# A change to a kernel

A Trainium2 kernel in raw Bass. Each change is traced through the code before it is run; then its result is given, and at the end why.

## The inputs

From the reference program:

~~~python
kernel_name = 'mk_cond_resid_d4_seqx_r2_d5ba03'
~~~

The reference program's inputs, by name, type and shape:

~~~text
x: float32 [32, 128, 512]
cond_256: float32 [32, 128]
mask_SxS_bk1: bool [128, 128]
L0_cond_Wqkv: float32 [1536, 512]
L0_cond_bqkv: float32 [1536]
L0_cond_Wout: float32 [512, 512]
L0_cond_bout: float32 [512]
L0_cond_Wc1: float32 [512, 640]
L0_cond_bc1: float32 [512]
L0_cond_Wc2: float32 [16, 512]
L0_cond_bc2: float32 [16]
L0_cond_We1: float32 [512, 128]
L0_cond_be1: float32 [512]
L0_cond_We2: float32 [512, 512]
L0_cond_be2: float32 [512]
L0_cond_ln_g: float32 [512]
L0_cond_ln_b: float32 [512]
L1_cond_Wq: float32 [512, 512]
L1_cond_Wk: float32 [512, 512]
L1_cond_Wv: float32 [512, 512]
L1_cond_Wo: float32 [512, 512]
L1_cond_rms_scale: float32 [512]
L1_cond_Wc: float32 [1024, 128]
L1_cond_bc: float32 [1024]
L2_cond_Wq: float32 [512, 512]
L2_cond_Wk: float32 [512, 512]
L2_cond_Wv: float32 [512, 512]
L2_cond_Wo: float32 [512, 512]
L2_cond_g1w: float32 [512, 128]
L2_cond_g1b: float32 [512]
L2_cond_b1w: float32 [512, 128]
L2_cond_b1b: float32 [512]
L2_cond_g2w: float32 [512, 128]
L2_cond_g2b: float32 [512]
L2_cond_b2w: float32 [512, 128]
L2_cond_b2b: float32 [512]
L2_cond_gate_w: float32 [2048, 512]
L2_cond_hid_w: float32 [2048, 512]
L2_cond_out_w: float32 [512, 2048]
L3_cond_q_right: float32 [4, 128]
L3_cond_spectral_gate: float32 [1, 1, 1, 128]
~~~

## The kernel

This version passes the check below. Parts that the changes do not touch are left out, as marked.

~~~python
from contextlib import ExitStack
import numpy as np
import concourse.bass as bass
from concourse import mybir
ALU = mybir.AluOpType
ACT = mybir.ActivationFunctionType
F32 = mybir.dt.float32
F32R = mybir.dt.float32r
F16 = mybir.dt.float16
BF16 = mybir.dt.bfloat16
AX_X = mybir.AxisListType.X
P = 128
B = 32
E = 512
CH = E // P
H = 16
HD = E // H
VW = HD + 2
T = 256
NB = T // P
G = B // NB
UNITS = NB * CH
# ... lines 23 to 25 left out
FG = B * P // FT
SWEEPS = 2
HC = HID // P // SWEEPS
# ... lines 29 to 31 left out
MASKED = -1e30
TURNED = 4
# ... lines 34 to 48 left out
class Splitter:
    def __init__(self, nc, hold, tag, loads, stage, there=0, staged=0):
        self.nc, self.loads, self.stage, self.there, self.staged = nc, loads, stage, there, staged
        self.stage_of = [n % len(stage) for n in range(len(loads))]
        self.before = [[m for m in range(there, n) if self.stage_of[m] == self.stage_of[n]] for n in range(len(loads))]
        self.loaded = [held(nc, hold, f"{tag}_w_loaded{n}") for n in range(len(stage))]
        self.high_done = held(nc, hold, f"{tag}_w_high")
        self.low_done = held(nc, hold, f"{tag}_w_low")
    def tile(self, n):
        return self.stage[self.stage_of[n]][:, 0:self.loads[n][0].shape[1]]
    def ready(self, n):
        return n + 1 - self.there
    def load(self, sp, n):
        if self.before[n]:
            sp.wait_ge(self.low_done, self.ready(self.before[n][-1]))
        sp.dma_start(self.tile(n), self.loads[n][0]).then_inc(self.loaded[self.stage_of[n]], 16)
    def high(self, act, n):
        if n >= self.staged:
            act.wait_ge(self.loaded[self.stage_of[n]], 16 * (len([m for m in self.before[n] if m >= self.staged]) + 1))
        self.nc.scalar.activation(self.loads[n][1], self.tile(n), ACT.Copy).then_inc(self.high_done, 1)
    def low(self, dve, n):
        _, high, low = self.loads[n]
        dve.wait_ge(self.high_done, self.ready(n))
        self.nc.vector.tensor_tensor(low, self.tile(n), f32(high), ALU.subtract).then_inc(self.low_done, 1)
def flat3(t):
    return t[:].rearrange("p c e -> p (c e)")
def prepare(nc, hold, k, a, weights, ahead, x_split):
    with ExitStack() as ctx:
        def sb(name, shape, dt=F32):
            return ctx.enter_context(nc.sbuf_tensor("prep_" + name, shape, dt))
        def sem(name):
            return held(nc, hold, "prep_" + name)
        w_c1c = sb("w_c1c", [P, E])
        w_e1 = sb("w_e1", [P, E])
        w_e2 = sb("w_e2", [P, CH, E])
        w_c = sb("w_c", [P, 2 * E])
        w_gb = sb("w_gb", [P, 4, E])
        pe_t = sb("pe_t", [P, CH, P])
        col = {n: k["packed"][n] for n in ("bc1", "be1", "bc", "rms", "g1b", "b1b", "g2b", "b2b")}
        cond, qr, gate = (k["packed"][n] for n in ("cond_t", "qr_t", "gate_t"))
        w_c2 = k["packed"]["L0_c2"].rearrange("p (c h) -> p c h", c=CH)
        row_pack = sb("row_pack", [B, 3 * E])
        rows = {n: row_pack[:, m * E:(m + 1) * E] for m, n in enumerate(("be2", "ln_g", "ln_b"))}
        mask8 = sb("mask8", [P, P], mybir.dt.uint8)
        maskf = sb("maskf", [P, P])
        ones_f = sb("ones_f", [P, P])
        silu_c = sb("silu_c", [P, B])
        relu1 = sb("relu1", [P, CH, B])
        fp = sb("fp", [B, E])
        fp_t = sb("fp_t", [P, CH, B])
        sq = sb("sq", [P, E])
        s1 = sb("s1", [P, 8])
        fa = sb("fa", [B, P])
        sc1 = sb("sc1", [P, CH, B])
        lq = sb("lq", [P, 4])
        rq = sb("rq", [P, 4])
        lm = sb("lm", [P, 16])
# ... lines 106 to 114 stand in the diff
        silu_done, squares_done, variance_done, fp_normed, fp_turned, logits_shifted, field_scaled = (
# ... lines 116 to 138 stand in the diff
                nc.gpsimd.memset(t[:], 1.0 if t is k["v1"] else 0.0)
# ... lines 140 to 150 stand in the diff
            pe.wait_ge(e2_loaded, 16)
            pe.wait_ge(relu_done, 1)
# ... lines 153 to 195 stand in the diff
            def done(ins):
                count[0] += 1
                ins.then_inc(dve_step, 1)
                dve.wait_ge(dve_step, count[0])
            nc.vector.memset(k["ones"][:], 1.0)
# ... lines 201 to 229 stand in the diff
            done(nc.vector.tensor_scalar(rq[:], qr[:], s1[:, 7:8], gate[:, 0:1], ALU.mult, ALU.mult))
            sl = [[1, -1, -1, -1], [1, 1, -1, 1], [1, 1, 1, -1], [1, -1, 1, 1]]
            il = [[0, 1, 2, 3], [1, 0, 3, 2], [2, 3, 0, 1], [3, 2, 1, 0]]
            sr = [[1, 1, 1, 1], [-1, 1, -1, 1], [-1, 1, 1, -1], [-1, -1, 1, 1]]
            for i in range(4):
# ... lines 235 to 241 stand in the diff
            done(nc.vector.tensor_scalar(s1[0:B, 0:1], s1[0:B, 0:1], -1.0 / E, None, ALU.mult))
            done(nc.vector.tensor_scalar(fp[:], fp[:], s1[0:B, 0:1], None, ALU.add))
            done(nc.vector.tensor_tensor(sq[0:B, :], fp[:], fp[:], ALU.mult))
            done(nc.vector.tensor_reduce(s1[0:B, 1:2], sq[0:B, :], AX_X, ALU.add))
            nc.vector.tensor_scalar(s1[0:B, 1:2], s1[0:B, 1:2], 1.0 / E, 1e-5, ALU.mult, ALU.add).then_inc(variance_done, 1)
            dve.wait_ge(deviation_done, 1)
# ... lines 248 to 291 stand in the diff
    with ExitStack() as ctx:
        def sb(name, shape, dt=F32):
            return ctx.enter_context(nc.sbuf_tensor(f"att_{name}", shape, dt))
        def sem(name):
            return held(nc, hold, f"att_{name}")
        def bank(name):
            return ctx.enter_context(nc.psum_tensor(f"att_{name}", [P, 512], F32))
        xf = sb("xf", [P, CH, T])
        xh, xl = hh[:, :, 0:T], hl[:, :, 0:T]
        xres = sb("xres", [P, CH, T])
        qh, ql = sb("qh", [P, CH, T], F32R), sb("ql", [P, CH, T], F32R)
        kh, kl = sb("kh", [P, CH, T], F32R), sb("kl", [P, CH, T], F32R)
        v1, v2, v3 = k["v1"], k["v2"], k["v3"]
        vf = sb("vf", [P, NB, E])
        vr = sb("vr", [P, NB, E])
        shifted = sb("shifted", [P, 2, 4, P])
        top = sb("top", [P, 2, 4])
        pq = sb("pq", [P, 2, 2, 4, P], F16)
        pt = sb("pt", [P, TURNED, 2, 4, P], F16)
        rz = sb("rz", [P, 2, 8])
        of = sb("of", [P, NB, E])
        oth, otl = sb("oth", [P, CH, T], F32R), sb("otl", [P, CH, T], F32R)
        tf = sb("tf", [P, 2, 2, T])
        th, tl = sb("th", [P, CH, T], F32R), sb("tl", [P, CH, T], F32R)
        tb = sb("tb", [P, CH, NB])
        fd = sb("fd", [P, NB])
        cz, ce, cc, c8, cf = (sb(n, [P, NB * H]) for n in ("cz", "ce", "cc", "c8", "cf"))
        part_h, part_l = sb("part_h", [P, CH // 2 * E], F32R), sb("part_l", [P, CH // 2 * E], F32R)
        gt, bt = ([sb(f"{n}{m}", [P, CH, NB]) for m in range(2)] for n in ("gt", "bt"))
        eps, root = sb("eps", [P, 1]), sb("root", [P, 1])
        with ExitStack() as first_layer:
            wh["c"], wl["c"] = (first_layer.enter_context(nc.sbuf_tensor(f"att_wc{part}", [P, CH, E], F32R)) for part in "hl")
# ... lines 324 to 326 left out
        halves = [slice(0, CH // 2), slice(CH // 2, CH)]
        SPLIT_AT = {0: (0, 1), 7: (2, 3), 8: (4, 5), 10: (6, 7)}
        loads = [(a["L0_" + n][:, m * CH // 2 * E:(m + 1) * CH // 2 * E], flat3(wh[n][:, part]), flat3(wl[n][:, part]))
                 for n in "ckqo" for m, part in enumerate(halves)]
        ws = Splitter(nc, hold, "att", loads, [spare[0][:], spare[1][:], vr[:].rearrange("p b e -> p (b e)")], staged=2)
# ... lines 332 to 336 left out
        def columns(w, m):
            return w[:, :, m * E // 2:(m + 1) * E // 2]
        bank_a = [bank("bank_a0"), bank("bank_a1")]
        bank_s = ctx.enter_context(nc.psum_tensor("att_bank_s", [P, 4, 512], F32))[:, :, 0:NB * P]
        bank_o = bank("bank_o")
        bank_b = bank("bank_b")
        x_loaded, x_high, x_split, x_normed = sem("x_loaded"), sem("x_high"), sem("x_split"), sem("x_normed")
        res_loaded, spare_loaded, res_ready = sem("res_loaded"), sem("spare_loaded"), sem("res_ready")
        a_full, a_free = [sem("a_full0"), sem("a_full1")], [sem("a_free0"), sem("a_free1")]
        k_high, q_high = sem("k_high"), sem("q_high")
        turned, turn_begun = [sem(f"turned{n}") for n in range(TURNED)], sem("turn_begun")
        load_begun, end_begun = sem("load_begun"), sem("end_begun")
        piece_loaded, piece_high, piece_low, piece_stored = (sem("piece_" + n) for n in ("loaded", "high", "low", "stored"))
        first_loaded, first_high, first_low = [sem("first_loaded0"), sem("first_loaded1")], sem("first_high"), sem("first_low")
        new_weights = {at: sem("new_w" + at[0] + str(at[1])) for at in PIECES}
        v_first, v_rest, v_second, v_split = sem("v_first"), sem("v_rest"), sem("v_second"), sem("v_split")
        t_high, t_split, tb_ready = sem("t_high"), sem("t_split"), sem("tb_ready")
        coh_sum, coh_z, coh_e, coh_step, fd_ready = sem("coh_sum"), sem("coh_z"), sem("coh_e"), sem("coh_step"), sem("fd_ready")
        s_full, top_ready, shift_done, exp_done = sem("s_full"), sem("top_ready"), sem("shift_done"), sem("exp_done")
        p_high, p_low = sem("p_high"), sem("p_low")
        pv_done, rz_step, o_free = sem("pv_done"), sem("rz_step"), sem("o_free")
        b_full, b_free, ot_high = sem("b_full"), sem("b_free"), sem("ot_high")
        sq_ready, sum_step = sem("sq_ready"), sem("sum_step")
        norm_step, eps_set, y_ready = [sem("norm_step0"), sem("norm_step1")], sem("eps_set"), sem("y_ready")
# ... lines 361 to 383 left out
        def pieces_of(i):
# ... lines 385 to 389 left out
            pieces, at = [], 0
# ... lines 391 to 397 left out
        def a_turn(p, fill):
# ... lines 399 to 402 left out
            early = values_first(j)
# ... lines 404 to 416 left out
        def readable(pieces, slot):
            early = ended(pieces, slot - 1) if 1 <= slot <= UNITS else []
# ... lines 419 to 476 left out
        def _(sp):
            def move(dram, n, tile, out, done):
                d = dram[bass.ds(n - ALL if beyond(n) else local(n), 1)].rearrange("g p c t -> (g p) c t")
                sp.dma_start(d if out else tile, tile if out else d).then_inc(done, 16)
            def load(n):
                if beyond(n):
                    sp.wait_ge(stored, 16 * (2 * G + n - ALL + 1))
                if isinstance(n, int) and n == 2 * G + 1:
                    sp.wait_ge(x_split, 2 * G)
# ... lines 486 to 488 left out
                elif positive(n) and not (isinstance(n, int) and n == 2 * G):
                    sp.wait_ge(x_split, n)
# ... lines 491 to 512 left out
            sp.sem_inc(x_loaded, 16)
            sp.sem_inc(x_high, 1)
            sp.sem_inc(x_split, 1)
# ... lines 516 to 537 left out
            def swap(i, u):
                for layer in (1, 2):
                    at = i - G * layer if isinstance(i, int) else None
# ... lines 541 to 559 left out
            def body(i):
# ... lines 561 to 580 left out
                if isinstance(i, int) and i == ALL - 2:
                    for n, d in enumerate((a["gate_w"], a["hid_w"])):
                        sp.dma_start(spare[n][:], d[:, 0:2].rearrange("p n c e -> p (n c e)")).then_inc(first_loaded[n], 16)
# ... lines 584 to 588 left out
        def _(pe):
# ... lines 590 to 593 left out
            def project(p, fill, part):
                kind, m = fill
                bk, n = a_turn(p, fill)
                if part == 0:
                    if positive(n):
                        pe.wait_ge(a_free[bk], n)
                    if isinstance(p, int) and p == 0 and m == 0 and kind in "ckq":
                        pe.wait_ge(ws.low_done, 2 * "ckq".index(kind) + 2)
# ... lines 602 to 610 left out
                if kind == "v":
                    for c in (2 * part, 2 * part + 1):
                        mm = mm3(bank_a[bk][:], xh[:, c, m * P:(m + 1) * P], xl[:, c, m * P:(m + 1) * P], wh["v"][:, c, :], wl["v"][:, c, :],
                                 first=(c == 0), last=(c == CH - 1))
                else:
                    o = 2 * m + part
                    x_h, x_l = (oth, otl) if kind == "o" else (xh, xl)
                    for c in range(CH):
                        mm = mm3(bank_a[bk][:, part * T:(part + 1) * T], wh[kind][:, c, o * P:(o + 1) * P], wl[kind][:, c, o * P:(o + 1) * P],
# ... lines 620 to 622 left out
            def scores(i, c):
# ... lines 624 to 633 left out
                for b in range(NB):
                    at = slice(b * P, (b + 1) * P)
                    for step, (q_t, k_t) in enumerate(((qh, kh), (qh, kl), (ql, kh))):
                        for h in range(4):
                            rows = slice(HD * h, HD * (h + 1))
                            mm = nc.tensor.matmul(bank_s[:, h, at], q_t[rows, c, at], k_t[rows, c, at], start=step == 0 and not masked,
                                                  stop=step == 2 and (b == NB - 1 or not masked))
                mm.then_inc(s_full, 1)
            def weigh_values(i, u):
# ... lines 643 to 649 left out
                for h in range(4):
                    o = ((u % 2) * 4 + h) * VW
                    passes = [(part, v) for part, values in ((0, (v1, v2, v3)), (1, (v1, v2))) for v in values]
                    for n, (part, v) in enumerate(passes):
                        mm = nc.tensor.matmul(bank_o[:, o:o + VW], pt[:, u % TURNED, part, h, :], v[:, b, 4 * c + h, :], start=(n == 0), stop=(n == len(passes) - 1))
                mm.then_inc(pv_done, 1)
            def coherence(i, b):
# ... lines 657 to 663 left out
                for c in range(CH):
                    mm = nc.tensor.matmul(both[:, 0:H], tl[:, c, b * P:(b + 1) * P], k["wc2"][:, c, 0:H], start=False, stop=(c == CH - 1), skip_group_check=True)
                if b == NB - 1:
                    mm.then_inc(b_full, 1)
            def sum_values(i, m):
                pe.wait_ge(b_free, b_turn(i, f"vsum{m}"))
                for b in range(NB):
                    out = bank_b[:, b * 256:(b + 1) * 256].rearrange("p (h d) -> p h d", h=8)
                    for n, v in enumerate((v1, v2, v3)):
                        mm = nc.tensor.matmul(out, k["ones_b"][:], v[:, b, 8 * m:8 * m + 8, 0:HD], start=(n == 0), stop=(n == 2))
                mm.then_inc(b_full, 1)
            def turn_output(g, m):
# ... lines 676 to 678 left out
                for c in range(2):
                    for b in range(NB):
                        o = 2 * m + c
                        mm = nc.tensor.transpose(bank_b[:, c * T + b * P:c * T + (b + 1) * P], of[:, b, o * P:(o + 1) * P], k["ident"][:])
                mm.then_inc(b_full, 1)
            def norm_sums(i):
                pe.wait_ge(b_free, b_turn(i, "norm"))
                for kind, n in norms(i):
                    pe.wait_ge(sum_step, 2 * (norm_turn(kind, n) + 1))
                    mm = nc.tensor.matmul(bank_b[:, kind * T:(kind + 1) * T], k["ones"][:], quarter[kind], start=True, stop=True)
# ... lines 689 to 732 left out
        def _(act):
            def read_fill(p, fill):
# ... lines 735 to 753 left out
                src = bank_a[bk][:].rearrange("p (c t) -> p c t", c=2)
                if kind == "c":
# ... lines 756 to 759 left out
                    for c in range(2):
                        for b in range(NB):
                            last = nc.scalar.activation(tf[:, m, c, b * P:(b + 1) * P], src[:, c, b * P:(b + 1) * P], ACT.Tanh, bias=tb[:, 2 * m + c, b:b + 1])
# ... lines 763 to 769 left out
                dst = (kh if kind == "k" else qh)
                if positive(UNITS * p):
                    act.wait_ge(s_full, PAIRS * (p - 1) + 2 * (m + 1))
                if layer == 0:
                    cols = k["bk"] if kind == "k" else k["bq"]
                    for c in range(2):
                        last = nc.scalar.activation(dst[:, 2 * m + c, :], src[:, c, :], ACT.Identity, bias=cols[:, 2 * m + c:2 * m + c + 1])
                else:
                    last = nc.scalar.activation(dst[:, 2 * m:2 * m + 2, :], src, ACT.Copy)
# ... lines 779 to 801 left out
            def deviations(i):
                act.wait_ge(b_full, b_turn(i, "norm") + 1)
                for kind, n in norms(i):
                    if positive(2 * local(n)):
                        act.wait_ge(norm_step[kind], 2 * local(n))
                    last = nc.scalar.activation(sd[kind], bank_b[:, kind * T:(kind + 1) * T], ACT.Sqrt, bias=eps[:, 0:1], scale=1.0 / E)
# ... lines 808 to 891 left out
        def _(dve):
# ... lines 893 to 961 left out
                    nc.vector.scalar_tensor_tensor(out=dst, in0=src[:, :, :, 0:HD], scalar=k["any_key"][:, 0:1], in1=scale,
                                                   op0=ALU.mult, op1=ALU.mult).then_inc(o_free, 1)
                else:
                    nc.vector.tensor_tensor(dst, src[:, :, :, 0:HD], scale, ALU.mult).then_inc(o_free, 1)
            def add_field(i, m):
# ... lines 967 to 969 left out
                for b in range(NB):
                    part = of[:, b, m * 256:(m + 1) * 256]
                    last = nc.vector.scalar_tensor_tensor(out=part, in0=bank_b[:, b * 256:(b + 1) * 256], scalar=fd[:, b:b + 1], in1=part, op0=ALU.mult, op1=ALU.add)
# ... lines 973 to 982 left out
            def norm_gains(kind, n):
# ... lines 984 to 986 left out
                at = bass.ds(NB * (n - ALL if beyond(n) else local(n)), NB)
# ... lines 988 to 992 left out
            def norm_scale(kind, n):
                tile, src = ((af, af), (xf[:], landing(n)))[kind]
# ... lines 995 to 998 left out
            def norm_add(n, m):
# ... lines 1000 to 1002 left out
                for c in (2 * m, 2 * m + 1):
                    for b in range(NB):
                        o = slice(b * P, (b + 1) * P)
                        last = nc.vector.scalar_tensor_tensor(out=residual(n)[:, c, o], in0=af[:, c, o], scalar=gt[0][:, c, b:b + 1], in1=residual(n)[:, c, o],
# ... lines 1007 to 1016 left out
            nc.vector.tensor_copy(tb[:], k["tanh_bias"][:, :, 0:NB]).then_inc(tb_ready, 1)
# ... lines 1018 to 1098 left out
                        nc.vector.tensor_copy(tb[:], k["tanh_bias"][:, :, bass.ds(NB * (i + 1), NB)]).then_inc(tb_ready, 1)
# ... lines 1100 to 1112 left out
        def _(pool):
            def low_x(n):
                pool.wait_ge(x_high, n + 1)
                high, low = operands(n)
# ... lines 1117 to 1129 left out
            def norm_end(n):
                pool.wait_ge(norm_step[1], 2 * local(n) + 2)
                pool.sem_inc(end_begun, 1)
                for c in range(CH):
                    for b in range(NB):
                        part = xf[:, c, b * P:(b + 1) * P]
                        last = nc.gpsimd.tensor_scalar(part, part, gt[1][:, c, b:b + 1], bt[1][:, c, b:b + 1], ALU.mult, ALU.add)
# ... lines 1137 to 1159 left out
def gated_mlp(nc, hold, k, x_in, layer_in, partial, x_out, w_gate, w_hid, w_out, wg, wu, hh_first, hl_first, last_stored):
    tag = "mlp"
    groups = SWEEPS * FG
    with ExitStack() as ctx:
        def sb(name, shape, dt=F32):
            return ctx.enter_context(nc.sbuf_tensor(f"{tag}_{name}", shape, dt))
        def sem(name):
            return held(nc, hold, f"{tag}_{name}")
        def bank(name):
            return ctx.enter_context(nc.psum_tensor(f"{tag}_{name}", [P, FT], F32))
        wo = [sb("woh", [P, HC, E], F32R), sb("wol", [P, HC, E], F32R)]
        loads = []
        for n in range(0, SWEEPS * HC, 2):
            at = n % HC
# ... lines 1174 to 1182 left out
        ws = Splitter(nc, hold, tag, loads, [sb(f"stage{n}", [P, 2 * E]) for n in range(2)] +
# ... lines 1184 to 1193 left out
        x_loaded, res_loaded, stored = sem("x_loaded"), sem("res_loaded"), sem("stored")
        layer_loaded, res_added = sem("layer_loaded"), sem("res_added")
        sq_ready, sum_step, sd_ready, norm_step, h_high, h_low = (sem(n) for n in ("sq_ready", "sum_step", "sd_ready", "norm_step", "h_high", "h_low"))
        turn_full, silu_done, prod_done, a_high, a_low, down_done = (sem(n) for n in ("turn_full", "silu_done", "prod_done", "a_high", "a_low", "down_done"))
        y_read, mix_step, eps_set, h_ready = sem("y_read"), sem("mix_step"), sem("eps_set"), sem("h_ready")
# ... lines 1199 to 1246 left out
        def _(sp):
            def move(n, dram, tile, out, done):
                for g in range(FT // T):
                    d = dram[bass.ds((FT // T) * n + g, 1)].rearrange("g p c t -> (g p) c t")
                    t = tile[:, :, g * T:(g + 1) * T]
                    sp.dma_start(d if out else t, t if out else d).then_inc(done, 16)
# ... lines 1253 to 1255 left out
            def body(j, odd):
# ... lines 1257 to 1280 left out
                elif second(j):
                    sp.wait_ge(mix_step, 4 * CH * (j - FG))
                    move(index(j - 1), x_out, ot, True, stored)
            iterate(sp, body)
            for i in range(CH):
                if i < CH - 1:
                    sp.wait_ge(mix_step, 4 * CH * (FG - 1) + 2 * (CH - 1) + i + 1)
# ... lines 1288 to 1293 left out
        def _(pe):
# ... lines 1295 to 1301 left out
            def down(j, c):
                pe.wait_ge(a_low, HC * j + c + 1)
                if isinstance(j, int) and j in (0, FG):
                    pe.wait_ge(ws.low_done, ws.ready((per_sweep if j else 0) + 3 * (c // 2) + 2))
# ... lines 1306 to 1308 left out
                for o in range(CH):
                    mm = mm3(bank_y[o][:], [w[:, c, o * P:(o + 1) * P] for w in wo], ah[:, c % 2, :], al[:, c % 2, :], c == 0, c == HC - 1)
                    if isinstance(j, int) and j == groups - 1 and c == HC - 1 and o < CH - 1:
                        mm.then_inc(sum_done, 1)
                mm.then_inc(down_done, 1)
            def body(j, odd):
                if positive(j):
                    pe.wait_ge(h_low, CH * j)
                for c in range(HC):
# ... lines 1318 to 1322 left out
                    if isinstance(j, int) and j in (0, FG) and j + c > 1:
                        pe.wait_ge(ws.low_done, ws.ready((per_sweep if j else 0) + 3 * (c // 2) + 1))
                    for w, bk in ((wg, bank_g[b]), (wu, bank_u[b])):
                        for e in range(CH):
                            mm = mm3(bk[:], [t[:, c, e, :] for t in w], hh[odd][:, e, :], hl[odd][:, e, :], e == 0, e == CH - 1)
                    mm.then_inc(turn_full, 1)
# ... lines 1329 to 1335 left out
        def _(act):
            def squares(n):
                act.wait_ge(x_loaded, 32 * n)
# ... lines 1339 to 1342 left out
            def deviation(n, b, count):
# ... lines 1344 to 1346 left out
                nc.scalar.activation(sd[:], bank_g[b][:], ACT.Sqrt, bias=eps[:, 0:1], scale=1.0 / E).then_inc(sd_ready, 1)
            def high_h(n, e, odd):
# ... lines 1349 to 1351 left out
                nc.scalar.activation(hh[odd][:, e, :], xf[:, e, :], ACT.Copy).then_inc(h_high, 1)
            act.wait_ge(eps_set, 1)
            ws.high(act, 2)
            def body(j, odd):
                first = isinstance(j, int) and j == 0
                for c in range(HC):
# ... lines 1358 to 1364 left out
                    nc.scalar.activation(sg[:, c % 2, :], bank_g[par(odd, pos(j, c))][:], ACT.Silu).then_inc(silu_done, 1)
# ... lines 1366 to 1370 left out
                    nc.scalar.activation(ah[:, c % 2, :], act_t[:, c % 2, :], ACT.Copy).then_inc(a_high, 1)
# ... lines 1372 to 1385 left out
            for i in range(CH):
                nc.scalar.activation(ot[:, i, :], yt[:, 0, :], ACT.Copy, scale=k["mix"][:, 4 * i:4 * i + 1]).then_inc(row_begun, 1)
            for m, t in enumerate(last_row, 1):
                act.wait_ge(y_read, CH * (groups - 1) + m + 1)
                nc.scalar.activation(t, yt[:, m, :], ACT.Copy, scale=k["mix"][:, 4 * i + m:4 * i + m + 1]).then_inc(row_begun, 1)
        @block.vector
        def _(dve):
            def norm_start(n):
                dve.wait_ge(sd_ready, n)
                nc.vector.tensor_copy(gt[:], k["g2"][:, :, bass.ds((FT // P) * index(n), FT // P)])
                nc.vector.tensor_copy(bt[:], k["b2"][:, :, bass.ds((FT // P) * index(n), FT // P)])
                nc.vector.reciprocal(rs[:], sd[:]).then_inc(norm_step, 1)
            def norm(n, e):
                dve.wait_ge(norm_step, (1 + CH) * (n - 1) + 1)
                nc.vector.tensor_tensor(xf[:, e, :], xf[:, e, :], rs[:], ALU.mult).then_inc(norm_step, 1)
                dve.wait_ge(norm_step, (1 + CH) * (n - 1) + e + 2)
                for b in range(FT // P):
                    part = xf[:, e, b * P:(b + 1) * P]
                    last = nc.vector.tensor_scalar(part, part, gt[:, e, b:b + 1], bt[:, e, b:b + 1], ALU.mult, ALU.add)
                last.then_inc(h_ready, 1)
# ... lines 1406 to 1408 left out
            def add_squares(n):
                dve.wait_ge(sq_ready, n)
                nc.vector.tensor_tensor(half[:], half[:], sqb[:], ALU.add).then_inc(sum_step, 1)
                dve.wait_ge(sum_step, 2 * n - 1)
                nc.vector.tensor_tensor(quarter[:], half[:, 0, :], half[:, 1, :], ALU.add).then_inc(sum_step, 1)
            def mix_row(n, i):
                at = 4 * CH * (n - FG) + 4 * i
                if i == 0:
                    dve.wait_ge(stored, 32 * n)
                nc.vector.tensor_scalar(ot[:, i, :], yt[:, 0, :], k["mix"][:, 4 * i:4 * i + 1], None, ALU.mult).then_inc(mix_step, 1)
                for m in range(1, 4):
                    dve.wait_ge(mix_step, at + m)
                    nc.vector.scalar_tensor_tensor(out=ot[:, i, :], in0=yt[:, m, :], scalar=k["mix"][:, 4 * i + m:4 * i + m + 1], in1=ot[:, i, :],
                                                   op0=ALU.mult, op1=ALU.add).then_inc(mix_step, 1)
            def read_sums(j, sweep):
# ... lines 1424 to 1428 left out
                for o in range(CH):
                    nc.vector.tensor_tensor((yt if sweep else res)[:, o, :], bank_y[o][:], res[:, o, :], ALU.add).then_inc(y_read, 1)
# ... lines 1431 to 1434 left out
            def body(j, odd):
                first = isinstance(j, int) and j == 0
                for c in range(HC):
# ... lines 1438 to 1443 left out
                    dve.wait_ge(silu_done, n + 1)
                    if positive(n - 1):
                        dve.wait_ge(a_low, n - 1)
                    nc.vector.tensor_tensor(act_t[:, c % 2, :], bank_u[par(odd, pos(j, c))][:], sg[:, c % 2, :], ALU.mult).then_inc(prod_done, 1)
# ... lines 1448 to 1464 left out
            at = 4 * CH * (FG - 1)
            for m in range(CH):
# ... lines 1467 to 1470 left out
                nc.vector.tensor_tensor(yt[:, m, :], bank_y[m][:], res[:, m, :], ALU.add).then_inc(y_read, 1)
# ... lines 1472 to 1474 left out
                for i in range(CH - 1):
                    if m == 1:
                        dve.wait_ge(row_begun, i + 1)
                    else:
                        dve.wait_ge(mix_step, at + (m - 2) * (CH - 1) + i + 1)
                    nc.vector.scalar_tensor_tensor(out=ot[:, i, :], in0=yt[:, m, :], scalar=k["mix"][:, 4 * i + m:4 * i + m + 1], in1=ot[:, i, :],
                                                   op0=ALU.mult, op1=ALU.add).then_inc(mix_step, 1)
        @block.gpsimd
        def _(pool):
            def body(j, odd):
                for c in range(HC):
                    n = HC * j + c
                    if c == 5 and not second(j):
                        pool.wait_ge(res_loaded, 32 * (j + 1))
                        pool.wait_ge(layer_loaded, 32 * (j + 1))
                        nc.gpsimd.tensor_tensor(res[:], res[:], yt[:], ALU.add).then_inc(res_added, 1)
# ... lines 1491 to 1493 left out
            for m, t in enumerate(last_row):
# ... lines 1495 to 1497 left out
                nc.gpsimd.tensor_tensor(ot[:, CH - 1, :], ot[:, CH - 1, :], t, ALU.add).then_inc(row_done, 1)
def build(nc, a, out):
    scratch = [nc.dram_tensor(f"resid{n}", (G, P, CH, T), F32, kind="Internal").ap() for n in range(4)]
    split = [nc.dram_tensor(f"split_{n}", (16, P, CH // 2 * E), F32, kind="Internal").ap() for n in "hl"]
    with ExitStack() as ctx:
        def keep(name, shape, dt=F32):
            return ctx.enter_context(nc.sbuf_tensor("keep_" + name, shape, dt))
        k = {n: keep(n, [P, CH, B]) for n in ("tanh_bias", "gain", "shift", "g1", "b1", "g2", "b2")}
        k["pack"] = keep("pack", [P, sum(PACKED.values())])
        starts = np.cumsum([0] + list(PACKED.values()))
        k["packed"] = {n: k["pack"][:, int(o):int(o) + w] for (n, w), o in zip(PACKED.items(), starts)}
        k |= {n: k["packed"][n] for n in ("bq", "bk", "bout")}
        k["ident"] = k["packed"]["eye"]
        k["bias_rows"] = keep("bias_rows", [P, E + NB * H])
        k["bv"], k["bc2"] = k["bias_rows"][:, 0:E], k["bias_rows"][:, E:]
        k["field"] = keep("field", [P, B])
        k["mix"] = keep("mix", [P, 16])
        k["any_key"] = keep("any_key", [P, 1])
        k["lift"] = keep("lift", [P, 1])
        k["ones"] = keep("ones", [P, P])
        k["ident_b"], k["mask"] = (keep(n, [P, P], BF16) for n in ("ident_b", "mask"))
        k["ones_b"] = keep("ones_b", [P, P], BF16)
        def phase(make, *args):
            hold = []
            make(nc, hold, k, *args)
            nc.clear_and_free_semaphores(hold)
            with nc.Block():
                pass
        w_gate, w_up = ([keep(f"w{n}{part}", [P, 2, CH, E], F32R) for part in "hl"] for n in ("gate", "up"))
        hh, hl = keep("hh", [P, CH, FT], F32R), keep("hl", [P, CH, FT], F32R)
        wh, wl = ({n: t[:, at] for t, names in ((w_gate[part], "kq"), (w_up[part], "vo")) for at, n in enumerate(names)} for part in range(2))
        def chunks(t):
            return t[:].rearrange("p a c e -> p (a c e)").rearrange("p (n c e) -> p n c e", n=HC, c=CH)
        with ExitStack() as actx:
            def shared(name, shape, dt):
                return actx.enter_context(nc.sbuf_tensor("keep_" + name, shape, dt))
            for n in ("v1", "v2", "v3"):
# ... lines 1535 to 1541 stand in the diff
            phase(attention, [a["x"], scratch[0], scratch[1]], scratch[0:3], wh, wl, a, *split, hh, hl, xin, spare, att_stored)
        phase(gated_mlp, scratch[2], scratch[1], scratch[3], out, a["gate_w"], a["hid_w"], a["out_w"], [chunks(t) for t in w_gate],
              [chunks(t) for t in w_up], hh, hl, att_stored)
def kernel(**inputs):
    import numpy as _np
    import concourse.bacc as _bacc
    from concourse import mybir as _mybir
    from concourse.bass_utils import run_bass_kernel_spmd as _run
    def cols(w):
        w = _np.asarray(w).T
        return w.reshape(w.shape[0] // P, P, w.shape[1]).transpose(1, 0, 2)
    def flat(w):
        w = cols(w)
        return w.reshape(P, -1)
    def by_chunk(v):
        return _np.asarray(v).reshape(-1, P).T
    g = {n.replace("_cond", ""): _np.asarray(v) for n, v in inputs.items()}
    arrays = {}
    arrays["x"] = g["x"].reshape(G, T, CH, P).transpose(0, 3, 2, 1)
    small = {"cond_t": g["cond_256"].T}
    arrays["mask"] = g["mask_SxS_bk1"]
    wqkv = g["L0_Wqkv"].reshape(3, E, E)
    bqkv = g["L0_bqkv"].reshape(3, E)
    for n, w in zip("qkvoc", (wqkv[0], wqkv[1], wqkv[2], g["L0_Wout"], g["L0_Wc1"][:, 0:E])):
        arrays["L0_" + n] = flat(w)
    small["L0_c2"] = flat(g["L0_Wc2"])
    arrays["w_next"] = _np.stack([cols(g[f"{layer}_W{n}"])[:, :, m * E // 2:(m + 1) * E // 2].reshape(P, -1) for layer in ("L1", "L2")
                                  for n, m in (("k", 0), ("q", 0), ("v", 0), ("v", 1), ("k", 1), ("q", 1), ("o", 0), ("o", 1))])
    arrays["w_c1c"] = g["L0_Wc1"][:, E:].T
    arrays["w_e1"] = g["L0_We1"].T
    arrays["w_e2"] = cols(g["L0_We2"])
    arrays["w_c"] = g["L1_Wc"].T
    arrays["w_gb"] = _np.stack([g[f"L2_{n}w"].T for n in ("g1", "b1", "g2", "b2")], axis=1)
    inv = _np.float32(10000.0) ** _np.repeat(_np.arange(0, E, 2, dtype=_np.float32) / _np.float32(E), 2)
    code = _np.sin(_np.arange(P, dtype=_np.float32)[:, None] / inv[None, :])
    arrays["pe_t"] = cols(code.astype(_np.float32))
    small["eye"] = _np.eye(P, dtype=_np.float32)
    small["bq"], small["bk"] = by_chunk(bqkv[0]), by_chunk(bqkv[1])
    small["bout"] = by_chunk(g["L0_bout"])
    arrays["bias_rows"] = _np.concatenate([bqkv[2]] + [g["L0_bc2"]] * NB)
    for n, v in (("bc1", "L0_bc1"), ("be1", "L0_be1"), ("bc", "L1_bc"), ("rms", "L1_rms_scale"), ("g1b", "L2_g1b"),
                 ("b1b", "L2_b1b"), ("g2b", "L2_g2b"), ("b2b", "L2_b2b")):
        small[n] = by_chunk(g[v])
    arrays["row_pack"] = _np.concatenate([g["L0_be2"], g["L0_ln_g"], g["L0_ln_b"]])
# ... lines 1586 to 1588 left out
    small["qr_t"] = g["L3_q_right"].T
    small["gate_t"] = g["L3_spectral_gate"].reshape(1, P).T
    arrays["pack"] = _np.concatenate([small[n] for n in PACKED], axis=1)
# ... lines 1592 to 1599 left out
~~~

## The check

Each version is built for the chip and then run in the instruction-level simulator with its race detector on. The run must end, and the outputs must be finite and agree with the reference within bounds. A version can fail by a data race, a semaphore race, a deadlock, NaN or inf, wrong values, a read of memory that it has not written, or a refusal by the build. The simulator fills memory that was never written with NaN and refuses most reads of bytes that still belong to an earlier tile.

## Change 1, to the kernel above

~~~diff
--- before.py
+++ after.py
@@ -106,9 +106,12 @@
         rm = sb("rm", [P, 16])
         tq = sb("tq", [P, 4])
         ps = [ctx.enter_context(nc.psum_tensor(f"prep_ps{n}", [P, 512], F32)) for n in range(8)]
-        ws = Splitter(nc, hold, "prep", weights, [sb("stage", [P, CH * E])])
+        products = sb("products", [P, 16])
+        ws = Splitter(nc, hold, "prep", weights, [sb(f"stage{n}", [P, CH // 2 * E]) for n in range(2)])
         x_loaded, x_high = sem("x_loaded"), sem("x_high")
-        small_loaded, e2_loaded, late_loaded, ahead_loaded = sem("small_loaded"), sem("e2_loaded"), sem("late_loaded"), sem("ahead_loaded")
+        first_loaded, c1c_loaded, e2_loaded, small_loaded = sem("first_loaded"), sem("c1c_loaded"), sem("e2_loaded"), sem("small_loaded")
+        c_loaded, pe_loaded, gb_loaded, ahead_loaded = sem("c_loaded"), sem("pe_loaded"), sem("gb_loaded"), sem("ahead_loaded")
+        relu_read, early_gains, tables_done, mix_step, scale_ready = sem("relu_read"), sem("early_gains"), sem("tables_done"), sem("mix_step"), sem("scale_ready")
         cond_done, fp_done, gb_done, turn_done, logits_done, c_done, field_done = (
             sem(n) for n in ("cond_done", "fp_done", "gb_done", "turn_done", "logits_done", "c_done", "field_done"))
         exp_done, relu_done, root_done, deviation_done, soft_done = (sem(n) for n in ("exp_done", "relu_done", "root_done", "deviation_done", "soft_done"))
@@ -116,23 +119,25 @@
             sem(n) for n in ("silu_done", "squares_done", "variance_done", "fp_normed", "fp_turned", "logits_shifted", "field_scaled"))
         dve_step = sem("dve_step")
         block = ctx.enter_context(nc.Block())
-        small = [(k["pack"][:], a["pack"]), (w_e1[:], a["w_e1"]), (w_c1c[:], a["w_c1c"]), (mask8[:], a["mask"]),
-                 (row_pack[:], a["row_pack"].partition_broadcast(B))]
-        late = [(pe_t[:], a["pe_t"]), (w_gb[:], a["w_gb"]), (w_c[:], a["w_c"]), (k["bias_rows"][:], a["bias_rows"].partition_broadcast(P))]
         @block.sync
         def _(sp):
-            for dst, src in small:
+            for dst, src in ((k["pack"][:], a["pack"]), (w_e1[:], a["w_e1"])):
+                sp.dma_start(dst, src).then_inc(first_loaded, 16)
+            sp.dma_start(w_c1c[:], a["w_c1c"]).then_inc(c1c_loaded, 16)
+            sp.dma_start(w_e2[:], a["w_e2"]).then_inc(e2_loaded, 16)
+            for dst, src in ((row_pack[:], a["row_pack"].partition_broadcast(B)), (mask8[:], a["mask"])):
                 sp.dma_start(dst, src).then_inc(small_loaded, 16)
-            sp.dma_start(w_e2[:], a["w_e2"]).then_inc(e2_loaded, 16)
-            for dst, src in late:
-                sp.dma_start(dst, src).then_inc(late_loaded, 16)
+            x, x_dram = ahead[0]
+            sp.dma_start(x, x_dram).then_inc(x_loaded, 16)
             for n in range(len(weights)):
                 ws.load(sp, n)
-            x, x_dram = ahead[0]
-            sp.dma_start(x, x_dram).then_inc(x_loaded, 16)
+            sp.dma_start(w_c[:], a["w_c"]).then_inc(c_loaded, 16)
+            sp.dma_start(pe_t[:], a["pe_t"]).then_inc(pe_loaded, 16)
+            sp.dma_start(w_gb[:], a["w_gb"]).then_inc(gb_loaded, 16)
+            sp.dma_start(k["bias_rows"][:], a["bias_rows"].partition_broadcast(P)).then_inc(ahead_loaded, 16)
             for dst, src in ahead[1:]:
                 sp.dma_start(dst, src).then_inc(ahead_loaded, 16)
-            sp.wait_ge(ahead_loaded, 16 * (len(ahead) - 1))
+            sp.wait_ge(ahead_loaded, 16 * len(ahead))
         @block.gpsimd
         def _(pool):
             for t in (k["v1"], k["v2"], k["v3"]):
@@ -140,11 +145,30 @@
             high, low = x_split
             pool.wait_ge(x_high, 1)
             nc.gpsimd.tensor_tensor(low, ahead[0][0], f32(high), ALU.subtract)
+            pool.wait_ge(tables_done, 1)
+            mix = k["mix"][:]
+            for m in range(4):
+                for i in range(4):
+                    to = (products[:] if m else mix)[:, 4 * i:4 * i + 4]
+                    last = nc.gpsimd.tensor_scalar(to, rm[:, 4 * m:4 * m + 4], lm[:, 4 * i + m:4 * i + m + 1], 0.0, ALU.mult, ALU.add)
+                last.then_inc(mix_step, 1)
+                pool.wait_ge(mix_step, max(1, 2 * m))
+                if m:
+                    nc.gpsimd.tensor_tensor(mix, mix, products[:], ALU.add).then_inc(mix_step, 1)
+                    pool.wait_ge(mix_step, 2 * m + 1)
+            nc.gpsimd.tensor_scalar(mix[:, 0:16:5], mix[:, 0:16:5], 1.0, 1.0, ALU.mult, ALU.add)
         @block.tensor
         def _(pe):
-            pe.wait_ge(small_loaded, 16 * len(small))
+            def gains_and_biases(n):
+                for c in range(CH):
+                    mm = nc.tensor.matmul(ps[1 + (n < 2)][:, (n % 2 * CH + c) * B:(n % 2 * CH + c + 1) * B], w_gb[:, n, c * P:(c + 1) * P], cond[:],
+                                          start=True, stop=True)
+                mm.then_inc(gb_done, 1)
+            pe.wait_ge(first_loaded, 32)
             for c in range(CH):
-                nc.tensor.matmul(ps[1][:, c * B:(c + 1) * B], w_e1[:, c * P:(c + 1) * P], cond[:], start=True, stop=True)
+                mm = nc.tensor.matmul(ps[1][:, c * B:(c + 1) * B], w_e1[:, c * P:(c + 1) * P], cond[:], start=True, stop=True)
+            mm.then_inc(relu_read, 1)
+            pe.wait_ge(c1c_loaded, 16)
             for c in range(CH):
                 mm = nc.tensor.matmul(ps[0][:, c * B:(c + 1) * B], w_c1c[:, c * P:(c + 1) * P], cond[:], start=True, stop=True)
             mm.then_inc(cond_done, 1)
@@ -153,43 +177,59 @@
             for c in range(CH):
                 mm = nc.tensor.matmul(ps[4][0:B, :], relu1[:, c, :], w_e2[:, c, :], start=(c == 0), stop=(c == CH - 1))
             mm.then_inc(fp_done, 1)
-            pe.wait_ge(late_loaded, 16 * len(late))
-            for n in range(4):
-                for c in range(CH):
-                    mm = nc.tensor.matmul(ps[2][:, (n * CH + c) * B:(n * CH + c + 1) * B], w_gb[:, n, c * P:(c + 1) * P], cond[:], start=True, stop=True)
-            mm.then_inc(gb_done, 1)
+            pe.wait_ge(c_loaded, 16)
+            pe.wait_ge(silu_done, 1)
+            for c in range(2 * CH):
+                mm = nc.tensor.matmul(ps[3][:, c * B:(c + 1) * B], w_c[:, c * P:(c + 1) * P], silu_c[:], start=True, stop=True)
+            mm.then_inc(c_done, 1)
+            pe.wait_ge(gb_loaded, 16)
+            for n in range(2):
+                gains_and_biases(n)
             pe.wait_ge(fp_normed, 1)
             for c in range(CH):
                 mm = nc.tensor.transpose(ps[5][:, c * B:(c + 1) * B], fp[:, c * P:(c + 1) * P], k["ident"][0:B, 0:B])
             mm.then_inc(turn_done, 1)
+            pe.wait_ge(pe_loaded, 16)
             pe.wait_ge(fp_turned, 1)
             for c in range(CH):
                 mm = nc.tensor.matmul(ps[6][0:B, 0:P], fp_t[:, c, :], pe_t[:, c, :], start=(c == 0), stop=(c == CH - 1))
             mm.then_inc(logits_done, 1)
-            pe.wait_ge(silu_done, 1)
-            for c in range(2 * CH):
-                mm = nc.tensor.matmul(ps[3][:, c * B:(c + 1) * B], w_c[:, c * P:(c + 1) * P], silu_c[:], start=True, stop=True)
-            mm.then_inc(c_done, 1)
+            for n in range(2, 4):
+                gains_and_biases(n)
             pe.wait_ge(field_scaled, 1)
             nc.tensor.transpose(ps[7][:, 0:B], fa[:], k["ident"][0:B, 0:B]).then_inc(field_done, 1)
         @block.scalar
         def _(act):
-            act.wait_ge(small_loaded, 16 * len(small))
+            def add_biases(names, n):
+                for name, bias in names:
+                    act.wait_ge(gb_done, n - n % 2 + 2)
+                    for c in range(CH):
+                        o = (n % 2 * CH + c) * B
+                        nc.scalar.activation(k[name][:, c, :], ps[1 + (n < 2)][:, o:o + B], ACT.Identity, bias=col[bias][:, c:c + 1])
+                    n += 1
+            act.wait_ge(first_loaded, 32)
             nc.scalar.activation(silu_c[:], cond[:], ACT.Exp, scale=-1.0).then_inc(exp_done, 1)
-            act.wait_ge(cond_done, 1)
+            act.wait_ge(squares_done, 1)
+            nc.scalar.activation(s1[:, 6:8], s1[:, 6:8], ACT.Sqrt).then_inc(root_done, 1)
+            act.wait_ge(relu_read, 1)
             for c in range(CH):
                 last = nc.scalar.activation(relu1[:, c, :], ps[1][:, c * B:(c + 1) * B], ACT.Relu, bias=col["be1"][:, c:c + 1])
             last.then_inc(relu_done, 1)
-            act.wait_ge(squares_done, 1)
-            nc.scalar.activation(s1[:, 6:8], s1[:, 6:8], ACT.Sqrt).then_inc(root_done, 1)
+            act.wait_ge(x_loaded, 16)
+            nc.scalar.activation(x_split[0], ahead[0][0], ACT.Copy).then_inc(x_high, 1)
+            for n in range(len(weights)):
+                ws.high(act, n)
             act.wait_ge(variance_done, 1)
             nc.scalar.activation(s1[0:B, 2:3], s1[0:B, 1:2], ACT.Sqrt).then_inc(deviation_done, 1)
+            act.wait_ge(c_done, 1)
+            for c in range(2 * CH):
+                to, at = (k["shift"], c) if c < CH else (sc1, c - CH)
+                last = nc.scalar.activation(to[:, at, :], ps[3][:, c * B:(c + 1) * B], ACT.Identity, bias=col["bc"][:, c:c + 1])
+            last.then_inc(scale_ready, 1)
+            add_biases((("g1", "g1b"), ("b1", "b1b")), 0)
             act.wait_ge(logits_shifted, 1)
             nc.scalar.activation(fa[:], fa[:], ACT.Exp, accum_out=s1[0:B, 5:6]).then_inc(soft_done, 1)
-            for n in range(len(weights)):
-                ws.high(act, n)
-            act.wait_ge(x_loaded, 16)
-            nc.scalar.activation(x_split[0], ahead[0][0], ACT.Copy).then_inc(x_high, 1)
+            add_biases((("g2", "g2b"), ("b2", "b2b")), 2)
         @block.vector
         def _(dve):
             count = [0]
@@ -201,29 +241,19 @@
             nc.vector.memset(k["lift"][:], LIFT)
             done(nc.vector.memset(ones_f[:], 1.0))
             nc.vector.tensor_copy(k["ones_b"][:], ones_f[:])
-            dve.wait_ge(small_loaded, 16 * len(small))
-            dve.wait_ge(exp_done, 1)
-            done(nc.vector.tensor_scalar_add(silu_c[:], silu_c[:], 1.0))
-            done(nc.vector.reciprocal(silu_c[:], silu_c[:]))
-            nc.vector.tensor_tensor(silu_c[:], silu_c[:], cond[:], ALU.mult).then_inc(silu_done, 1)
+            dve.wait_ge(first_loaded, 32)
             nc.vector.tensor_tensor(sq[:, 0:B], cond[:], cond[:], ALU.mult)
             done(nc.vector.tensor_tensor(sq[:, B:B + 4], qr[:], qr[:], ALU.mult))
             nc.vector.tensor_reduce(s1[:, 6:7], sq[:, 0:B], AX_X, ALU.add)
             done(nc.vector.tensor_reduce(s1[:, 7:8], sq[:, B:B + 4], AX_X, ALU.add))
             nc.vector.tensor_scalar_add(s1[:, 6:8], s1[:, 6:8], 1e-8).then_inc(squares_done, 1)
-            dve.wait_ge(cond_done, 1)
-            for c in range(CH):
-                nc.vector.tensor_scalar_add(k["tanh_bias"][:, c, :], ps[0][:, c * B:(c + 1) * B], col["bc1"][:, c:c + 1])
+            dve.wait_ge(exp_done, 1)
+            done(nc.vector.tensor_scalar_add(silu_c[:], silu_c[:], 1.0))
+            done(nc.vector.reciprocal(silu_c[:], silu_c[:]))
+            nc.vector.tensor_tensor(silu_c[:], silu_c[:], cond[:], ALU.mult).then_inc(silu_done, 1)
             done(nc.vector.tensor_copy(k["wc2"][:, :, 0:H], w_c2[:]))
             nc.vector.tensor_tensor(k["wc2"][:, :, H:2 * H], w_c2[:], f32(k["wc2"][:, :, 0:H]), ALU.subtract)
             nc.vector.tensor_copy(k["ident_b"][:], k["ident"][:])
-            done(nc.vector.tensor_copy(maskf[:], mask8[:]))
-            nc.vector.tensor_scalar(k["mask"][:], maskf[:], MASKED, None, ALU.mult)
-            done(nc.vector.tensor_reduce(tq[:, 0:1], maskf[:], AX_X, ALU.add))
-            done(nc.vector.tensor_scalar(tq[:, 0:1], tq[:, 0:1], -1.0, float(P), ALU.mult, ALU.add))
-            done(nc.vector.tensor_scalar_min(tq[:, 0:1], tq[:, 0:1], 1.0))
-            done(nc.vector.reciprocal(tq[:, 1:2], tq[:, 0:1]))
-            nc.vector.tensor_tensor(k["any_key"][:], tq[:, 0:1], tq[:, 1:2], ALU.mult)
             dve.wait_ge(root_done, 1)
             done(nc.vector.reciprocal(s1[:, 6:8], s1[:, 6:8]))
             nc.vector.tensor_scalar(lq[:], cond[:, 0:4], s1[:, 6:7], None, ALU.mult)
@@ -235,7 +265,20 @@
                 for j in range(4):
                     nc.vector.tensor_scalar(lm[:, 4 * i + j:4 * i + j + 1], lq[:, il[i][j]:il[i][j] + 1], float(sl[i][j]), None, ALU.mult)
                     last = nc.vector.tensor_scalar(rm[:, 4 * i + j:4 * i + j + 1], rq[:, il[i][j]:il[i][j] + 1], float(sr[i][j]), None, ALU.mult)
-            done(last)
+            last.then_inc(tables_done, 1)
+            dve.wait_ge(cond_done, 1)
+            for c in range(CH):
+                nc.vector.tensor_scalar_add(k["tanh_bias"][:, c, :], ps[0][:, c * B:(c + 1) * B], col["bc1"][:, c:c + 1])
+            dve.wait_ge(small_loaded, 32)
+            done(nc.vector.tensor_copy(maskf[:], mask8[:]))
+            nc.vector.tensor_scalar(k["mask"][:], maskf[:], MASKED, None, ALU.mult)
+            done(nc.vector.tensor_reduce(tq[:, 0:1], maskf[:], AX_X, ALU.add))
+            done(nc.vector.tensor_scalar(tq[:, 0:1], tq[:, 0:1], -1.0, float(P), ALU.mult, ALU.add))
+            done(nc.vector.tensor_scalar_min(tq[:, 0:1], tq[:, 0:1], 1.0))
+            done(nc.vector.reciprocal(tq[:, 1:2], tq[:, 0:1]))
+            nc.vector.tensor_tensor(k["any_key"][:], tq[:, 0:1], tq[:, 1:2], ALU.mult)
+            for n in range(len(weights)):
+                ws.low(dve, n)
             dve.wait_ge(fp_done, 1)
             done(nc.vector.tensor_tensor(fp[:], ps[4][0:B, :], rows["be2"][:], ALU.add))
             done(nc.vector.tensor_reduce(s1[0:B, 0:1], fp[:], AX_X, ALU.add))
@@ -248,44 +291,19 @@
             done(nc.vector.reciprocal(s1[0:B, 3:4], s1[0:B, 2:3]))
             done(nc.vector.scalar_tensor_tensor(out=fp[:], in0=fp[:], scalar=s1[0:B, 3:4], in1=rows["ln_g"][:], op0=ALU.mult, op1=ALU.mult))
             nc.vector.tensor_tensor(fp[:], fp[:], rows["ln_b"][:], ALU.add).then_inc(fp_normed, 1)
-            dve.wait_ge(gb_done, 1)
-            for n, (name, bias) in enumerate((("g1", "g1b"), ("b1", "b1b"), ("g2", "g2b"), ("b2", "b2b"))):
-                if n == 1:
-                    dve.wait_ge(turn_done, 1)
-                    nc.vector.tensor_copy(fp_t[:], ps[5][:, 0:CH * B].rearrange("p (c b) -> p c b", c=CH)).then_inc(fp_turned, 1)
-                for c in range(CH):
-                    o = (n * CH + c) * B
-                    nc.vector.tensor_scalar_add(k[name][:, c, :], ps[2][:, o:o + B], col[bias][:, c:c + 1])
+            dve.wait_ge(turn_done, 1)
+            nc.vector.tensor_copy(fp_t[:], ps[5][:, 0:CH * B].rearrange("p (c b) -> p c b", c=CH)).then_inc(fp_turned, 1)
+            dve.wait_ge(scale_ready, 1)
+            for c in range(CH):
+                nc.vector.tensor_scalar(k["gain"][:, c, :], sc1[:, c, :], 1.0, col["rms"][:, c:c + 1], ALU.add, ALU.mult)
             dve.wait_ge(logits_done, 1)
             done(nc.vector.reduce_max(s1[0:B, 4:5], ps[6][0:B, 0:P], AX_X))
             nc.vector.tensor_scalar(fa[:], ps[6][0:B, 0:P], s1[0:B, 4:5], None, ALU.subtract).then_inc(logits_shifted, 1)
-            for m in range(4):
-                for i in range(4):
-                    row = k["mix"][:, 4 * i:4 * i + 4]
-                    if m == 0:
-                        last = nc.vector.tensor_scalar(row, rm[:, 0:4], lm[:, 4 * i:4 * i + 1], None, ALU.mult)
-                    else:
-                        last = nc.vector.scalar_tensor_tensor(out=row, in0=rm[:, 4 * m:4 * m + 4], scalar=lm[:, 4 * i + m:4 * i + m + 1],
-                                                              in1=row, op0=ALU.mult, op1=ALU.add)
-                done(last)
-            for i in range(4):
-                nc.vector.tensor_scalar_add(k["mix"][:, 5 * i:5 * i + 1], k["mix"][:, 5 * i:5 * i + 1], 1.0)
             dve.wait_ge(soft_done, 1)
             done(nc.vector.reciprocal(s1[0:B, 4:5], s1[0:B, 5:6]))
             nc.vector.tensor_scalar(fa[:], fa[:], s1[0:B, 4:5], FIELD, ALU.mult, ALU.mult).then_inc(field_scaled, 1)
-            dve.wait_ge(c_done, 1)
-            for c in range(CH):
-                nc.vector.tensor_scalar_add(k["shift"][:, c, :], ps[3][:, c * B:(c + 1) * B], col["bc"][:, c:c + 1])
-            for c in range(CH):
-                o = (CH + c) * B
-                last = nc.vector.tensor_scalar(sc1[:, c, :], ps[3][:, o:o + B], col["bc"][:, CH + c:CH + c + 1], 1.0, ALU.add, ALU.add)
-            done(last)
-            for c in range(CH):
-                nc.vector.tensor_scalar(k["gain"][:, c, :], sc1[:, c, :], col["rms"][:, c:c + 1], None, ALU.mult)
             dve.wait_ge(field_done, 1)
             nc.vector.tensor_copy(k["field"][:], ps[7][:, 0:B])
-            for n in range(len(weights)):
-                ws.low(dve, n)
 def attention(nc, hold, k, x_in, x_out, wh, wl, a, split_h, split_l, hh, hl, xin, spare, stored):
     w_next = a["w_next"]
     ALL = 3 * G
@@ -1535,7 +1553,8 @@
                 k[n] = shared(n, [P, NB, H, VW], BF16)
             k["wc2"] = shared("wc2", [P, CH, 2 * H], F32R)
             xin, spare = shared("xin", [P, CH, T], F32), [shared(f"spare{n}", [P, CH // 2 * E], F32) for n in range(2)]
-            early = [(a["L0_v"], flat3(wh["v"]), flat3(wl["v"]))]
+            halves = [slice(m * CH // 2, (m + 1) * CH // 2) for m in range(2)]
+            early = [(a["L0_v"][:, m * CH // 2 * E:(m + 1) * CH // 2 * E], flat3(wh["v"][:, part]), flat3(wl["v"][:, part])) for m, part in enumerate(halves)]
             ahead = [(xin[:], a["x"][0])] + [(t[:], a["L0_c"][:, m * CH // 2 * E:(m + 1) * CH // 2 * E]) for m, t in enumerate(spare)]
             att_stored = nc.alloc_semaphore("att_stored")
             phase(prepare, a, early, ahead, (hh[:, :, 0:T], hl[:, :, 0:T]))
~~~

### Trace

1. Hunks in order.
- Hunk 1: new SBUF `products` [128,16]; `stage` [P,2048] becomes two stages [P,1024]; new semaphores `first_loaded`, `c1c_loaded`, `c_loaded`, `pe_loaded`, `gb_loaded`, `relu_read`, `early_gains`, `tables_done`, `mix_step`, `scale_ready`.
- Hunk 2: SP loads are reordered onto those semaphores; `bias_rows` joins `ahead_loaded`.
- Hunk 3: Pool builds `k["mix"]` from `rm`, `lm`; PE gains `gains_and_biases` (banks `ps[2]`, `ps[1]`) and `relu_read`.
- Hunk 4: PE order changes; ACT takes the bias adds of `ps[3]`, `ps[2]`, `ps[1]`; the splits move earlier.
- Hunk 5: DVE does the squares before the silu; mask block leaves.
- Hunk 6: `done(last)` becomes `tables_done`; `tanh_bias`, mask block and `ws.low` move here.
- Hunk 7: DVE loses the gains, mix and shift blocks; `gain` becomes `(sc1 + 1) * rms`.
- Hunk 8: `early` becomes two halves of `L0_v`.

2. DMA counts. `first_loaded` gets `pack` and `w_e1`, waited at 32 by PE, ACT, DVE. `small_loaded` gets two DMAs, waited at 32. `ahead` has 3 entries: `bias_rows` plus `ahead[1:]` give 48, and `16 * len(ahead)` is 48. The others carry one DMA, waited at 16. The Trainium skill, "DMA: Bandwidth & Descriptors", says only the full count means all data landed; every wait here is a full total.

3. First readers. `cond`, `qr`, `gate`, `col`, `w_c2`, `ident` live in `pack`, covered by `first_loaded` on PE, ACT and DVE. `w_c1c`, `w_e2`, `w_c`, `w_gb`, `pe_t` each have their PE wait before the first matmul. `mask8` and `rows` are read by DVE after `dve.wait_ge(small_loaded, 32)`. Pool reads `ahead[0][0]` after `x_high`, which ACT raises after `x_loaded`.

4. Splitter, two loads and two stages. `stage_of` = [0,1], `before` = [[],[]], so SP waits on nothing. `high(n)` waits `loaded[n] >= 16`; `low(n)` waits `high_done >= n+1`. Source [128,1024]; `flat3(wh["v"][:, part])` is 2×512 = 1024. Attention's `loads` uses the same expression. Space: stages total 8 KiB as before, `products` adds 64 bytes per partition, 1 semaphore leaves and 10 arrive; the total cannot be formed from the printed lines.

5. Can the waits form a cycle? One feasible order: DVE raises `squares_done` after `first_loaded`; ACT raises `exp_done`, then `root_done`; DVE raises `silu_done`, `tables_done`; PE raises `relu_read`, `cond_done`; ACT `relu_done`, `x_high`, `high_done` 2; PE `fp_done`, `c_done`, `gb_done` 2; DVE `ws.low`, `variance_done`; ACT `deviation_done`, `scale_ready`, first biases; DVE `fp_normed`; PE `turn_done`; DVE `fp_turned`; PE `logits_done`, `gb_done` 4; DVE `logits_shifted`; ACT `soft_done`; DVE `field_scaled`; PE `field_done`. Each wait is met by an earlier item.

6. `ps[1]` reuse. `ps[1 + (n < 2)]` is `ps[2]` for n = 0, 1 and `ps[1]` for n = 2, 3. Do the n = 2 matmuls overwrite columns 0–127 before ACT's Relu reads them? PE passed `pe.wait_ge(relu_done, 1)` long before, and `relu_done` sits on the last Relu. Closed. The Relu itself follows `relu_read`, placed on the last `ps[1]` matmul; PE then writes `ps[0]`, another bank.

7. `add_biases`. Call n = 0: waits `0-0+2` = 2, then n = 1: `1-1+2` = 2. Call n = 2: 4 and 4. So ACT reads a bank only after both groups written into it have ended. The Trainium skill, "PSUM — Partial Sum Buffer", says matmuls complete in program order and that two engines on one bank collide; here `gb_done >= 2` means `ps[2]` is finished, and `>= 4` means `ps[1]` is finished. Offsets: n = 0 gives o = 0..96, n = 1 gives 128..224, equal on both sides; g1, b1, g2, b2 match the stacking of `w_gb`. Each matmul is its own `start=True` group; clearing bits leaves the data.

8. Bank owners. `ps[0]` is read by DVE after `cond_done`; `ps[3]` by ACT only after `c_done`; `ps[4]`–`ps[7]` by DVE after their semaphores. No bank has two readers.

9. `shift` and `gain`. c = 0..3 writes `k["shift"][:, c]` with bias `bc[c]`; c = 4..7 writes `sc1[:, c-4]` with `bc[c]`. DVE waits `scale_ready`, placed on the last one, then computes `(sc1 + 1.0) * rms`: the old value, up to rounding. One immediate and one pointer scalar is the form already used for `fa` with `FIELD`.

10. Pool mix loop. m = 0: four writes of `mix` rows, increment to 1, wait `max(1,0)` = 1. m = 1: `products`, count 2, wait 2; add, count 3, wait 3. m = 2: 4, wait 4; 5, wait 5. m = 3: 6, wait 6; 7, wait 7. Every read of `products` follows a wait on its last write, and every rewrite follows the wait on the add that read it. Row i receives the sum of `rm[4m:4m+4] * lm[4i+m]`, as before. The last op does `x*1+1` on columns 0, 5, 10, 15, the old `5 * i`. All operands are SBUF, and each core stays on its own partitions.

11. `lm`, `rm` across engines. `last` is the final `rm` write; the final `lm` write precedes it on DVE's strict FIFO queue. Pool waits `tables_done >= 1`. With `done(last)` removed, `count` is unaffected, and DVE never touches `lm`, `rm` again.

12. Same-engine neighbours on DVE. The Trainium skill, "VectorE: DVE Perf Modes", warns that a same-engine read after write needs a semaphore. `sq[:, 0:B]` is read after `done` on the next write; `s1[:, 6:7]` likewise. `s1[:, 6:8]`: DVE write, `squares_done`, ACT Sqrt, `root_done`, DVE reciprocal under `done`. `silu_c` keeps its chain. `tq` and `maskf` keep their `done`s. `sq[0:B, :]` is rewritten after several `done` waits. `s1[0:B, 4:5]` is rewritten by `done(nc.vector.reciprocal(...))` after being read by the subtract; `soft_done` depends on `logits_shifted`, which that subtract raises. The removed mix block's waits are therefore not needed.

13. ACT neighbours. The x copy, `ws.high`, Sqrt and Identity ops write disjoint tiles. `fa`: DVE, ACT, DVE, PE, each hand-over on a semaphore. Unsignalled final writes (`g2`, `b2`, `mix`, `low`) end at the phase boundary; how `held` and the clearing treat the unused `early_gains` is in lines left out.

14. Weighing. No cycle, count mismatch or unordered access was found. The riskiest new access is PE rewriting `ps[1]` for n = 2, 3 and ACT rereading it; `pe.wait_ge(relu_done, 1)` and `act.wait_ge(gb_done, n - n % 2 + 2)` close it. The residual risk is a builder refusal of a Pool operand or the semaphore count. The version is expected to pass.

Verdict before the run: it passes the check (chance of passing: 80 in 100).

### Result

The version passed the check. It also gave the right result on a Trainium2 chip.

## Why change 1 passed

A near version failed with a data race:

~~~text
PsumBankConflict: PSUM bank conflict (core 0): Activation READ(prep_ps2) and the earlier PE WRITE(prep_ps2) both use PSUM bank 2, partitions 0-31, and nothing orders them: the earlier instruction is PE instruction #28 and engine Activation is only synchronized with PE instructions through #24.
Prior Instruction I-139 :  PE Matmult out=[dt.float32@prep_ps2_set+224:[[512, 128], [1, 32]]] in=[dt.float32@keep_pack_set:[[277, 128], [1, 32]], dt.float32@prep_w_gb_set+896:[[2048, 128], [1, 128]]] start_tensor_calc=True stop_tensor_calc=True tile_size=(128, 128) tile_position=(0, 0)  update:S[prep_gb_done]++1
[cut]
~~~

From that version to this one:

~~~diff
--- before.py
+++ after.py
@@ -203,5 +203,5 @@
             def add_biases(names, n):
                 for name, bias in names:
-                    act.wait_ge(gb_done, n + 1)
+                    act.wait_ge(gb_done, n - n % 2 + 2)
                     for c in range(CH):
                         o = (n % 2 * CH + c) * B
~~~

It holds because ACT reads a gains bank only after PE has finished both groups in it. `gains_and_biases(n)` writes `ps[1 + (n < 2)]`: n = 0 fills columns 0–127 of `ps[2]`, n = 1 columns 128–255, and each raises `gb_done` by 1. `act.wait_ge(gb_done, n - n % 2 + 2)` gives 2, 2, 4, 4.

The near version had `act.wait_ge(gb_done, n + 1)`, so ACT's read for n = 0 waited for 1 only. The message fits. PE issues 4 + 4 + 4 + 8 + 4 = 24 matmuls through n = 0, and ACT is synchronized "through #24". I-139, PE #28, writes `prep_ps2_set+224` from `prep_w_gb_set+896` (512 + 3 × 128), which is n = 1, c = 3. The read is likely that of n = 0, on disjoint columns.

The deciding rule is in the Trainium skill, "PSUM — Partial Sum Buffer": two engines on one bank and quadrant collide even on disjoint columns, giving a hardware error and mostly wrong reads. The message agrees. Waiting for 3 at n = 2 would expose `ps[1]` in the same way (not run). Before the change, a single `gb_done` increment after all 16 matmuls gave this protection.

The trace in hindsight. Step 7 decided it: waits 2, 2, 4, 4 and the bank rule; its offset 224 is I-139's. Step 14 names the right line but stresses `ps[1]`, while the near version failed on `ps[2]`.

Step 4 is false in "1 semaphore leaves and 10 arrive": `Splitter` makes one `loaded` semaphore per stage, so the second stage adds one and 11 arrive.

Step 13 left the unused `early_gains` open. Only `held` is in left-out lines; the clearing call, `nc.clear_and_free_semaphores(hold)`, is printed in `phase`. Step 9 argued legality by likeness to the `fa` form, whose scalar order is the reverse. Step 11 took DVE queue order as completion order for the last `lm` write. The build and run settle the Pool operands, the semaphore count and the space.

To carry over. When one semaphore increment after a run of matmuls is split into one per group, and several groups share a PSUM bank and quadrant, check that the reader's wait counts through the last group written into that bank, not just the group whose columns it reads, or that PE waits for the reader before it writes the later groups, as `pe.wait_ge(relu_done, 1)` does for `ps[1]`.
